# A change to a kernel

A Trainium2 kernel in Tile. Each change is traced through the code before it is run; then its result is given, and at the end why.

## The inputs

The reference program's inputs, by name, type and shape:

~~~text
x: float32 [4, 512, 512]
ctx_2048: float32 [4, 64, 512]
itok_Sx4_0_63: int32 [512, 4]
g_xattn: float32 [2]
g_ffn: float32 [2]
L0_xattn_desc_router: float32 [64, 512]
L0_xattn_W_q: float32 [512, 512]
L0_xattn_b_q: float32 [512]
L0_ffn_gate_w: float32 [32, 512]
L0_ffn_bias: float32 [32]
L0_ffn_w_gate: float32 [32, 256, 512]
L0_ffn_w_up: float32 [32, 256, 512]
L0_ffn_w_down: float32 [32, 512, 256]
L0_ffn_sg: float32 [256, 512]
L0_ffn_su: float32 [256, 512]
L0_ffn_sd: float32 [512, 256]
L1_ffn_router_w: float32 [8, 512]
L1_ffn_gate_w: float32 [8, 512, 352]
L1_ffn_up_w: float32 [8, 512, 352]
L1_ffn_down_w: float32 [8, 352, 512]
L1_ffn_s_gate_w: float32 [512, 704]
L1_ffn_s_gate_b: float32 [704]
L1_ffn_s_up_w: float32 [512, 704]
L1_ffn_s_up_b: float32 [704]
L1_ffn_s_down_w: float32 [704, 512]
L1_ffn_s_down_b: float32 [512]
~~~

## The kernel

This version passes the check below. Parts that the changes do not touch are left out, as marked.

~~~python
import math
from contextlib import ExitStack
import concourse.bass as bass
import concourse.tile as tile
from concourse import mybir
from concourse._compat import with_exitstack
from concourse.masks import make_identity
F32 = mybir.dt.float32
I32 = mybir.dt.int32
AF = mybir.ActivationFunctionType
ALU = mybir.AluOpType
AX = mybir.AxisListType
PSUM = bass.MemoryType.PSUM
DRAM = bass.MemoryType.DRAM
P = 128
B, S, D = 4, 512, 512
T = B * S
NT = T // P
TB = S // P
DC = D // P
N = 64
KSET = 4
HEADS = 16
HD = D // HEADS
E0, K0, I0, CAP = 32, 6, 256, 192
SCALE0 = 1.5
# ... lines 27 to 45 stand in the diff
f2 h0 t0 j t0*2 f2 m2 h0 m2 t0*2 m2*3 n1 h1 e0 h1*2 g0*2 h1*3 t1 r0 t1*2 h1*2 e0*2 t1 e0 t1*2 r0 e0 r0 t1*2
# ... lines 47 to 55 stand in the diff
PLACE = {t: (g, j) for g, ts in enumerate(GROUPS) for j, t in enumerate(ts)}
EPS = 1e-5
BIG = 3.0e38
SENT = -3.3e38
HIT = 3.3e38
EXP = [1.000000032258689, 0.4999999419164143, 0.16666430800008777, 0.041668004726484326,
       0.008374195651311374, 0.0013843606757282282]
# ... lines 63 to 73 left out
):
    nc = tc.nc
    V, A, G, PE = nc.vector, nc.scalar, nc.gpsimd, nc.tensor
    const = ctx.enter_context(tc.tile_pool(name="const", bufs=1))
    dram = ctx.enter_context(tc.tile_pool(name="dram", bufs=1, space=DRAM))
    sm = ctx.enter_context(tc.tile_pool(name="sm", bufs=2))
    work = ctx.enter_context(tc.tile_pool(name="work", bufs=2))
# ... lines 81 to 87 stand in the diff
    y4_dram = dram.tile([2 * T, D], F32, name="y4_dram")
    xs = [const.tile([P, D], F32, name=f"x{t}") for t in range(NT)]
    lnT = [const.tile([P, DC, S], F32, name=f"lnT{g}") for g in range(B)]
    descT_sb = const.tile([P, DC, N], F32, name="descT_sb")
    nc.sync.dma_start(out=descT_sb, in_=descT)
    wq_sb = []
    for ec in range(DC):
        wq = work.tile([P, D], F32, name=f"wq{ec}", tag="row", bufs=NROW)
        nc.sync.dma_start(out=wq, in_=w_q[ec * P : (ec + 1) * P, :])
        wq_sb.append(wq)
# ... lines 98 to 109 left out
    for g in range(B):
        if g % 2 == 0:
            for h in range(2):
                nc.sync.dma_start(out=lnT[g + h], in_=xT[g + h])
        for t in GROUPS[g]:
            nc.sync.dma_start(out=xs[t], in_=x[t * P : (t + 1) * P, :])
# ... lines 116 to 128 left out
    G.affine_select(
        out=tri, in_=ones, compare_op=ALU.is_gt, fill=0.0, base=0,
        pattern=[[1, P]], channel_multiplier=-1,
# ... lines 132 to 134 left out
    tokid = const.tile([P, NT], I32, name="tokid")
    G.iota(tokid, pattern=[[P, NT]], base=0, channel_multiplier=1)
    tok1 = const.tile([P, NT], F32, name="tok1")
    G.tensor_scalar(tok1, tokid, 1.0, None, ALU.add)
    scope12 = ExitStack()
    sm12 = scope12.enter_context(tc.tile_pool(name="sm12", bufs=1))
    tri1 = sm12.tile([P, P], F32, name="tri1")
    G.tensor_tensor(tri1, tri, ident, ALU.add)
    ident2 = sm12.tile([P, N], F32, name="ident2")
    G.tensor_tensor(ident2, ident[:, :N], ident[:, N:], ALU.add)
    iota_i = sm12.tile([P, N], I32, name="iota_i")
    G.iota(iota_i, pattern=[[1, N]], base=0, channel_multiplier=0)
    iota_f = sm12.tile([P, N], F32, name="iota_f")
# ... lines 148 to 158 stand in the diff
    G.memset(odd[:, :, 2], 1.0)
    expert_i = sm12.tile([P, NQ, 3], I32, name="expert_i")
    G.iota(expert_i, pattern=[[2, NQ], [0, 3]], base=0, channel_multiplier=0)
    expert = const.tile([P, NQ, 3], F32, name="expert")
    G.tensor_copy(expert, expert_i)
    G.tensor_tensor(expert, expert, odd, ALU.add)
# ... lines 165 to 176 stand in the diff
    flat0 = wall.rearrange("p w n -> p (w n)")
    wbuf0 = [flat0[:, w * W0 : (w + 1) * W0] for w in range(NW0)]
    def rsqrt_near(y, w, a):
        q = w[1]
        V.tensor_scalar(y.bitcast(I32), a.bitcast(I32), -0.5, 1597463007.0, ALU.mult, ALU.add)
        V.tensor_tensor(w[0], y, y, ALU.mult)
        V.tensor_tensor(w[0], w[0], a, ALU.mult)
# ... lines 184 to 195 left out
    def exp_parts(e, c, m, q):
# ... lines 197 to 199 left out
        V.tensor_scalar(m, m, magic, None, ALU.subtract)
# ... lines 201 to 211 left out
    def transposed(dst, src, name, part=slice(0, P)):
# ... lines 213 to 225 left out
    before = ExitStack()
    ENG = mybir.EngineType
    before.enter_context(tc.manual_schedule(engines={ENG.PE, ENG.DVE, ENG.Activation}))
    inv_sqrt_d = 1.0 / math.sqrt(D)
    NP = 2 * TB
    def tiles2(p):
        return [GROUPS[2 * p + a][k] for k in range(B) for a in range(2)]
    zero = work.tile([P, D], F32, name="zero", tag="row", bufs=NROW)
    G.memset(zero, 0.0)
# ... lines 235 to 241 stand in the diff
    itok_f = sm12.tile([P, TB, KSET], F32, name="itok_f")
    V.tensor_copy(itok_f, itok_sb)
    mask, bm = chain[:, 0, :].rearrange("p (g n) -> p g n", n=N), sm12.tile([P, TB, N], F32, name="bm")
    hit = chain[:, 1:5, :].rearrange("p a n -> p (a n)").rearrange("p (k g n) -> p k g n", k=KSET, n=N)
    for k in range(KSET):
        G.tensor_tensor(
            hit[:, k], iota_f[:, None, :].to_broadcast([P, TB, N]),
            itok_f[:, :, k : k + 1].to_broadcast([P, TB, N]), ALU.subtract,
# ... lines 250 to 253 left out
    V.tensor_scalar(bm, mask, 1.0, BIG, ALU.subtract, ALU.mult)
# ... lines 255 to 266 left out
    msum = sm12.tile([P, 1], F32, name="msum")
    mrow = work.tile([P, D], F32, name="mrow", tag="sg")
    A.activation(mrow, pm, AF.Identity, accum_out=msum)
    V.tensor_scalar(msum, msum, -1.0 / D, None, ALU.mult)
    V.tensor_scalar(mrow, mrow, msum, None, ALU.add)
    bq_desc = sm12.tile([1, N], F32, name="bq_desc")
# ... lines 273 to 277 left out
    mT = sm12.tile([P, DC, N], F32, name="mT")
    A.copy(mT, pmt[:, :DC, :])
    V.scalar_tensor_tensor(
        mask, pmt[:, None, DC, :].to_broadcast([P, TB, N]), inv_sqrt_d, mask, ALU.mult, ALU.mult
    )
    V.tensor_tensor(bm, bm, mask, ALU.add)
    s1 = sm12.tile([P, NP, N + 6], F32, name="s1")
    G.memset(s1[:, :, N:], SENT)
    v1, rep1 = [sm12.tile([P, NP, 8], F32, name=n) for n in ("v1", "rep1")]
    G.memset(rep1, SENT)
    PARTS = [[0], [1], [2, 3]]
# ... lines 289 to 291 left out
    def look1(u):
        n = len(tiles1(u))
        s6 = sm12.tile([P, n, 6], F32, name=f"s61_{u}", tag=f"s61_{u}")
        mv = stats1[u] = sm12.tile([P, n, 2], F32, name=f"mv1_{u}", tag=f"mv1_{u}")
        for j, t in enumerate(tiles1(u)):
            V.bn_stats(s6[:, j, :], xs[t])
            V.bn_aggr(mv[:, j, :], s6[:, j, :])
            yield
    def score1(p):
        pss = ps.tile([P, S], F32, name=f"pss{p}", tag="g")
        for c in range(DC):
            for a in range(2):
                PE.matmul(
                    pss[a * N : (a + 1) * N, :], lhsT=mT[:, c, :], rhs=lnT[2 * p + a][:, c, :],
# ... lines 306 to 308 left out
        sT = work.tile([P, S], F32, name=f"sT{p}", tag="sg")
# ... lines 310 to 314 left out
    def pick1(u):
        na = len(PARTS[u])
        n = B * na
        a = sm12.tile([P, 3, n], F32, name=f"a1_{u}", tag="a1", bufs=2)
# ... lines 319 to 324 left out
        p, a0 = divmod(PARTS[u][0], 2)
        V.tensor_tensor(
            sv, scores1[p].rearrange("p k (a n) -> p a k n", n=N)[:, a0 : a0 + na],
            rs.rearrange("p (a k) -> p a k", a=na)[:, :, :, None].to_broadcast([P, na, B, N]), ALU.mult,
        )
        g = PARTS[u][0]
        V.tensor_tensor(sv, sv, bm[:, g : g + na, None, :].to_broadcast([P, na, B, N]), ALU.add)
# ... lines 332 to 334 left out
        V.tensor_tensor(d, v[:, :, 1], v[:, :, 0], ALU.subtract)
# ... lines 336 to 341 left out
        wa = wa1[u] = sm12.tile([P, n, N], F32, name=f"wa{u}", tag=f"wa{n}")
        V.tensor_tensor(wa, s[:, :, :N], v[:, :, 0:1].to_broadcast([P, n, N]), ALU.is_equal)
        V.tensor_tensor(wa, wa, r[:, :, None].to_broadcast([P, n, N]), ALU.max)
# ... lines 345 to 347 left out
    norms2 = [sm12.tile([P, 5, NP], F32, name=f"n2_{p}") for p in range(2)]
    def mix1(u):
        na = len(PARTS[u])
        p, off = divmod(PARTS[u][0], 2)
# ... lines 352 to 357 left out
        wT = work.tile([P, 2, 2, P], F32, name=f"wT{u}", tag="xnT", bufs=3)
        A.copy(wT[:, :na], pw)
        yield
        def sums(kk, a):
            for r in range(2):
# ... lines 363 to 366 left out
                h = slice(r * N, (r + 1) * N)
                PE.matmul(po, lhsT=wT[h, a, kk, :], rhs=ctx_sb[h, kk, :], start=True, stop=True)
                V.scalar_tensor_tensor(
                    xs[t], po, gates1[u][:, j : j + 1], xs[t], ALU.mult, ALU.add, accum_out=a5[:, 4, i : i + 1]
# ... lines 371 to 373 left out
        def squares(i):
            t = tiles2(p)[i]
            sq = work.tile([P, S], F32, name=f"sq{t}", tag="sg")
            A.activation(sq, xs[t], AF.Square, bias=a5[:, 0, i : i + 1], accum_out=a5[:, 1, i : i + 1])
        for h in range(na):
# ... lines 379 to 382 left out
            means(slice(some[0], some[-1] + 1, some[1] - some[0]))
# ... lines 384 to 386 left out
    def cols(t):
        g, j = PLACE[t]
        return lnT[g][:, :, j * P : (j + 1) * P]
    def norm2(p):
        nm, ss, va, nb, _ = [norms2[p][:, j, :] for j in range(5)]
# ... lines 392 to 397 left out
    def rows2_(p):
        rs, nb = norms2[p]
        for j, t in enumerate(tiles2(p)):
            h = hs[t] = work.tile([P, D], F32, name=f"h{t}", tag="row", bufs=NROW)
            if p == 0:
                A.activation(h, xs[t], AF.Identity, bias=nb[:, j : j + 1], scale=rs[:, j : j + 1])
            else:
                V.tensor_scalar(h, xs[t], rs[:, j : j + 1], nb[:, j : j + 1], ALU.mult, ALU.add)
            nc.sync.dma_start(out=h_dram[t * P : (t + 1) * P, :D], in_=h)
            yield
    def turn2(p):
        for t in tiles2(p):
            transposed(cols(t), hs.pop(t), f"pth{t}")
            yield
    lgs = {}
    def logits2(p):
        pl = ps.tile([P, S], F32, name=f"pl{p}", tag="u")
        for c in range(DC):
            for a in range(2):
                PE.matmul(
                    pl[a * E0 : (a + 1) * E0, :], lhsT=gate0_sb[:, c, :], rhs=lnT[2 * p + a][:, c, :],
# ... lines 419 to 421 left out
        lT = work.tile([P, S], F32, name=f"lT{p}", tag="sg")
# ... lines 423 to 426 left out
        lgs[p] = sm12.tile([P, NP * E0], F32, name=f"lg{p}", tag="lg", bufs=2)
        A.copy(lgs[p], plt.rearrange("p k e -> p (k e)"))
        yield
    s2 = sm12.tile([P, NP, E0 + 2], F32, name="s2")
    G.memset(s2[:, :, E0:], SENT)
    v2, rep2 = [sm12.tile([P, NP, 8], F32, name=n) for n in ("v2", "rep2")]
    G.memset(rep2, SENT)
    sel2 = sm12.tile([P, B, TB, E0], F32, name="sel2")
    rows2 = sm12.tile([P, B, TB, E0], F32, name="rows2")
    G.memset(rows2[:, :, 0, :], 0.0)
    def gate2(p):
        lg, (w, u, z, c, m, q, _) = lgs[p], [chain[:, j, :] for j in range(7)]
# ... lines 439 to 458 left out
        V.tensor_tensor(s2[:, :, :E0], sc, bias0_sb[:, None, :].to_broadcast([P, NP, E0]), ALU.add)
        mr = flat[:, 3 * NP * E0 :][:, : NP * (E0 + 2)].rearrange("p (j e) -> p j e", e=E0 + 2)
        top_picks(s2, K0, E0, v2, rep2, mr)
        sel = sel2[:, :, 2 * p : 2 * p + 2, :]
        V.tensor_scalar(
            sel, mr.rearrange("p (k a) e -> p k a e", a=2)[:, :, :, :E0], HIT, None, ALU.is_equal
        )
        if p == 0:
            V.tensor_copy(rows2[:, :, 1, :], sel2[:, :, 0, :])
            V.tensor_tensor(rows2[:, :, 2, :], sel2[:, :, 0, :], sel2[:, :, 1, :], ALU.add)
        else:
            V.tensor_tensor(rows2[:, :, 3, :], rows2[:, :, 2, :], sel2[:, :, 2, :], ALU.add)
        yield
        sc4 = sc.rearrange("p (k a) e -> p k a e", a=2)
        V.tensor_tensor(sc4, sc4, sel, ALU.mult)
        r = sm12.tile([P, NP], F32, name=f"r2_{p}", tag="r2")
        V.tensor_reduce(r, sc, AX.X, ALU.add)
        V.reciprocal(r, r)
        V.tensor_scalar(r, r, SCALE0, gf[:, 0:1], ALU.mult, ALU.mult)
        wts = sm12.tile([P, B, 2, E0], F32, name=f"wts{p}", tag="wts")
        V.tensor_tensor(
            wts.rearrange("p k a e -> p (k a) e"), sc, r[:, :, None].to_broadcast([P, NP, E0]), ALU.mult
# ... lines 481 to 485 left out
    def load_w0(w, wgu_d, wd_d):
        wgu = wbuf0[w % NW0][:, : 2 * DC * I0].rearrange("p (c i) -> p c i", c=DC)
        wd = wbuf0[w % NW0][:, 2 * DC * I0 :].rearrange("p (c d) -> p c d", d=D)
# ... lines 489 to 496 left out
    def shared0(g, wgu, wd, early):
        it = work.tile([P, I0 // P, S], F32, name=f"it0s_{g}", tag="it")
        for ic in range(I0 // P):
            pg = ps.tile([P, S], F32, name=f"pg0s_{g}_{ic}", tag="g")
            pu = ps.tile([P, S], F32, name=f"pu0s_{g}_{ic}", tag="u")
            for i0, p_ in ((0, pg), (I0, pu)):
                for c in range(DC):
                    PE.matmul(
                        p_, lhsT=wgu[:, c, i0 + ic * P : i0 + (ic + 1) * P], rhs=lnT[g][:, c, :],
# ... lines 506 to 508 left out
            sg = work.tile([P, 512], F32, name=f"sg0s_{g}_{ic}", tag="sg")
# ... lines 510 to 518 left out
        for j, t in enumerate(GROUPS[g]):
            po = ps.tile([P, D], F32, name=f"po0s_{t}", tag="o")
            if early:
                PE.matmul(po, lhsT=ident, rhs=xs[t], start=True, stop=False)
# ... lines 523 to 527 left out
            if early:
                A.copy(xs[t], po)
            else:
                V.tensor_tensor(xs[t], po, xs[t], ALU.add)
            yield
    def run(steps):
        for _ in steps:
            pass
    def filler():
        while True:
            pj = ps_t.tile([P, DC, P], F32, name="pj", tag="pt")
            PE.matmul(pj.rearrange("p c t -> p (c t)"), lhsT=ones, rhs=ctx_sb[:, 0, :], start=True, stop=True)
            yield
    def in_steps(order, does):
        does = does | {"j": filler()}
        for what in order.split():
            what, _, n = what.partition("*")
            for _ in range(int(n or 1)):
                next(does[what])
        for what, steps in does.items():
            assert what == "j" or next(steps, None) is None
    upto = sm12.tile([P, B + 1, E0], F32, name="upto")
    G.memset(upto[:, 0, :], 0.0)
    row_sum = sm12.tile([P, B, E0], F32, name="row_sum")
    look2 = const.tile([P, NT2], I32, name="look2")
    tok2 = const.tile([P, NT2], F32, name="tok2")
    slots2 = slot_no.rearrange("p q r -> p (q r)")
    get2 = const.tile([P, NT2], I32, name="get2")
    rows_of = const.tile([P, NT, 8], I32, name="rows_of")
    key2, kept2 = [
        chain[:, j : j + 2, :].rearrange("p a n -> p (a n)").rearrange("p (t e) -> p t e", e=E0) for j in (2, 4)
    ]
    prior = rows2.rearrange("p k j e -> p (k j) e")
    def count2():
        V.tensor_tensor(row_sum, rows2[:, :, 3, :], sel2[:, :, 3, :], ALU.add)
        for k in range(B):
            V.tensor_tensor(upto[:, k + 1, :], upto[:, k, :], row_sum[:, k, :], ALU.add)
        V.tensor_tensor(rows2, rows2, upto[:, :B, None, :].to_broadcast([P, B, TB, E0]), ALU.add)
        yield
        ptot = ps.tile([P, NT, E0], F32, name="ptot", tag="g")
        PE.matmul(ptot[:, : NT - 1, :], lhsT=ones, rhs=prior[:, 1:, :], start=True, stop=True)
        PE.matmul(ptot[:, NT - 1, :], lhsT=ones, rhs=upto[:, B, :], start=True, stop=True)
        yield
        pcnt = ps.tile([P, B, P], F32, name="pcnt", tag="u")
        for k in range(B):
            PE.matmul(pcnt[:, k, :], lhsT=sel2[:, k, :, :], rhs=tri1, start=True, stop=False)
            PE.matmul(pcnt[:, k, :], lhsT=rows2[:, k, :, :], rhs=ones, start=False, stop=True)
        counts = work.tile([P, B, P], F32, name="counts", tag="row", bufs=NROW)
        A.copy(counts, pcnt)
        nc.sync.dma_start(out=cnt_dram[: NT * E0, :].rearrange("(k p) t -> p k t", p=P), in_=counts)
        yield
        ppos = ps.tile([P, NT, E0], F32, name="ppos", tag="o")
        PE.matmul(ppos, lhsT=tri, rhs=sel2.rearrange("p k j e -> p (k j) e"), start=True, stop=False)
        PE.matmul(ppos, lhsT=ones, rhs=prior, start=False, stop=True)
# ... lines 582 to 590 stand in the diff
            V.scalar_tensor_tensor(
                lookf[p_, :, r], in_tile[p_, h, s_::2], float(E0), expert[p_, :, r], ALU.mult, ALU.add
            )
        V.tensor_copy(look2, lookf.rearrange("p q r -> p (q r)"))
        V.scalar_tensor_tensor(
            tok2, lookf.rearrange("p q r -> p (q r)"), float(P // E0), neg4e.rearrange("p q r -> p (q r)"),
# ... lines 597 to 612 stand in the diff
    for p in range(2):
        does |= {f"b{p}": score1(p), f"n{p}": norm2(p), f"h{p}": rows2_(p), f"t{p}": turn2(p), f"g{p}": logits2(p)}
        does |= {f"r{p}": gate2(p), f"e{p}": shared0(p, *ws0, True)}
    for u in range(len(PARTS)):
        does |= {f"c{u}": look1(u), f"f{u}": pick1(u), f"m{u}": mix1(u)}
    in_steps(FIRST_ORDER, does)
    before.close()
# ... lines 620 to 640 left out
    def parts0(i):
        q, r = divmod(i, 3)
        if r == 1:
            return [(slice(0, HC), 2 * q), (slice(HC, P), 2 * q + 1)]
        return [(slice(0, P), 2 * q + r // 2)]
    def weights0(e):
        weights[e] = load_w0(1 + e, wgu0[e], wd0[e])
    FIND = [range(0, 2), range(2, 4)] + [range(i, i + 4) for i in range(4, NT2, 4)]
    found = {}
    def find0(k):
        found[k] = work.tile([P, 4, P], F32, name=f"found{k}", tag="xn")
        for j, i in enumerate(FIND[k]):
            G.indirect_dma_start(
# ... lines 654 to 657 left out
                bounds_check=(NT + 1) * E0 - 1,
# ... lines 659 to 661 left out
    def count0(k):
        c, n, f = slice(FIND[k][0], FIND[k][-1] + 1), len(FIND[k]), found.pop(k)
        V.tensor_tensor(f[:, :n], f[:, :n], slots2[:, c, None].to_broadcast([P, n, P]), ALU.is_le)
        tok = tok2[:, c]
        ct = sm.tile([P, 4], F32, name=f"ct{k}", tag="ct")
        V.tensor_reduce(ct[:, :n], f[:, :n], AX.X, ALU.add)
        V.tensor_tensor(tok, tok, ct[:, :n], ALU.add)
        V.tensor_scalar(get2[:, c], tok, float(T - 1), None, ALU.min)
    def get0(i):
        rows0[i] = work.tile([P, D + E0], F32, name=f"xb{i}", tag="row", bufs=NROW)
        G.indirect_dma_start(
# ... lines 673 to 676 left out
            bounds_check=T - 1,
            oob_is_err=False,
        )
    xbTs = [lnT[q][:, :, : 3 * P] for q in range(2)]
    H0 = P + HC
    def in0(i):
        q, r = divmod(i, 3)
        xb = rows0.pop(i)
        transposed(xbTs[q % 2][:, :, r * P : (r + 1) * P], xb, f"ptb{i}")
        share[i] = sm.tile([P, 1], F32, name=f"share{i}", tag="share", bufs=8)
        for p_, e in parts0(i):
            V.tensor_copy(share[i][p_, :], xb[p_, D + e : D + e + 1])
    def up0(e):
        q, s_ = divmod(e, 2)
        x_ = xbTs[q % 2][:, :, s_ * H0 : (s_ + 1) * H0]
        two = [ps.tile([P, 2, H0], F32, name=f"{n}{e}", tag=n) for n in "gu"]
        for a, p_ in enumerate(two):
            for ic in range(2):
                for c in range(DC):
                    PE.matmul(
                        p_[:, ic, :], lhsT=weights[e][0][:, c, a * I0 + ic * P : a * I0 + (ic + 1) * P],
                        rhs=x_[:, c, :], start=(c == 0), stop=(c == DC - 1),
                    )
        sg = work.tile([P, 2, H0], F32, name=f"sgb{e}", tag="sg")
        A.activation(sg, two[0], AF.Silu)
        its[e] = work.tile([P, 2, H0], F32, name=f"itb{e}", tag="it")
        V.tensor_tensor(its[e], two[1], sg, ALU.mult)
    def down0(i):
        po = ps.tile([P, D], F32, name=f"pob{i}", tag="o")
        for ic in range(I0 // P):
            for p_, e in parts0(i):
                n = p_.stop - p_.start
                at = (P if e % 2 == 0 else 0) if n < P else (0 if e % 2 == 0 else HC)
                PE.matmul(
                    po[p_, :], lhsT=its[e][:, ic, at : at + n], rhs=weights[e][1][:, ic, :],
                    start=(ic == 0), stop=(ic == I0 // P - 1),
                )
        y = work.tile([P, D], F32, name=f"y{i}", tag="row", bufs=NROW)
        V.tensor_scalar(y, po, share.pop(i), None, ALU.mult)
        return y
    def mean3(b):
        pmn = ps.tile([P, D], F32, name=f"pmn{b}", tag="o")
        h = slice(b % 2 * N, (b % 2 + 1) * N)
        PE.matmul(pmn, lhsT=inv_n[h, :], rhs=ctx_sb[h, b // 2, :], start=True, stop=True)
        for t in range(b * TB, (b + 1) * TB):
            n = N if t % TB == TB - 1 else P
            V.scalar_tensor_tensor(xs[t][:n, :], pmn[:n, :], gx[:n, 1:2], xs[t][:n, :], ALU.mult, ALU.add)
# ... lines 724 to 734 left out
    k2 = sm12.tile([P, NT, 8], F32, name="k2")
    for t in range(NT):
        V.max(out=k2[:, t, :], in_=key2[:, t, :])
    V.tensor_scalar(rows_of, k2, -1.0, zrow[:, 0, 0:1], ALU.mult, ALU.add)
    some = [t for t in range(NT) if FETCH[t] < K0]
    over = sm12.tile([P, len(some)], F32, name="over")
    for j, t in enumerate(some):
        V.tensor_scalar(over[:, j : j + 1], k2[:, t, FETCH[t] : FETCH[t] + 1], 0.0, None, ALU.is_gt)
    beyond = const.tile([P, 1], I32, name="beyond")
    mean3(0)
    mean3(1)
    count0(2)
    get0(4)
    get0(5)
# ... lines 749 to 754 stand in the diff
        k = (i + 6) // 4 + 1
        if i % 4 == 2 and k < len(FIND):
            count0(k)
            find = find0(k + 1) if k + 1 < len(FIND) else iter(())
        if i + 6 < NT2:
            get0(i + 6)
        next(find, None)
        y = down0(i)
        e = 2 * q + NW0 - 1 + r
        if r and e < E0:
# ... lines 765 to 771 stand in the diff
            pov = ps.tile([P, len(some)], F32, name="pov", tag="o")
            PE.matmul(pov, lhsT=ones, rhs=over, start=True, stop=True)
            n_over = sm12.tile([P, 1], F32, name="n_over")
            V.tensor_reduce(n_over, pov, AX.X, ALU.add)
            V.tensor_copy(beyond, n_over)
    in0(0)
    in0(1)
# ... lines 779 to 789 stand in the diff
        after0(i)
# ... lines 791 to 805 stand in the diff
    sel4 = [c4.tile([P, T2, E1], F32, name=f"sel4_{i}") for i in range(2)]
    for i in range(2):
        G.memset(s4[i][:, :, E1:], SENT)
        G.memset(rep4[i], SENT)
    prior4 = c4.tile([P, NT + 1, E1], F32, name="prior4")
    G.memset(prior4[:, 0, :], 0.0)
    base_i = c4.tile([P, E1], I32, name="base_i")
    G.iota(base_i, pattern=[[-T, E1]], base=E1 * T, channel_multiplier=0)
    base4 = c4.tile([P, E1], F32, name="base4")
    G.tensor_copy(base4, base_i)
    ent = c4.tile([P, NT, 2, 2], F32, name="ent")
    ent_i = c4.tile([P, NT, 2], I32, name="ent_i")
    for i in range(2):
        for k in range(2):
            g, g2 = TURN[2 * i : 2 * i + 2]
            G.iota(
                ent_i[:, i * T2 : (i + 1) * T2, k].rearrange("p (g j) -> p g j", g=2),
                pattern=[[(g2 - g) * P, 2], [TB * P, TB]], base=1 + k * T + g * P, channel_multiplier=1,
# ... lines 824 to 826 left out
    for h in range(2):
        G.affine_select(
            out=cmask[h * N : (h + 1) * N, :], in_=ones[h * N : (h + 1) * N, :N], compare_op=ALU.is_ge,
            fill=0.0, base=0, pattern=[[-1, N]], channel_multiplier=1,
# ... lines 831 to 839 left out
    G.iota(
        tile_i[:, :NTS].rearrange("p (k w) -> p k w", w=NW), pattern=[[1, NTS // NW], [NTS // NW, NW]],
        base=0, channel_multiplier=0,
    )
    G.iota(tile_i[:, NTS:], pattern=[[1, NT4 - NTS]], base=NTS, channel_multiplier=0)
    stats4 = [c4.tile([P, 3, TB], F32, name=f"st4_{g}") for g in range(B)]
    def look4(t):
        g, j = PLACE[t]
        V.tensor_scalar(stats4[g][:, 1, j : j + 1], stats4[g][:, 0, j : j + 1], -1.0 / D, None, ALU.mult)
        sq = work.tile([P, D], F32, name=f"sq4_{t}", tag="xn")
# ... lines 850 to 880 stand in the diff
        V.tensor_scalar(a[:, 0, :], stats4[g][:, 2, :], 1.0 / D, EPS, ALU.mult, ALU.add)
        rs = rsqrt(a[:, 0, :], TB, f"ln4_{tag}")
        V.tensor_tensor(a[:, 1, :], stats4[g][:, 1, :], rs, ALU.mult)
        return rs, a[:, 1, :]
    rows4n = {}
    def norm4(g):
        rs, nb = scales4(g, f"d{g}")
        for j, t in enumerate(GROUPS[g]):
            yield
            rows4n[t] = work.tile([P, D], F32, name=f"xn4_{t}", tag="row", bufs=NROW)
            A.activation(rows4n[t], xs[t], AF.Identity, bias=nb[:, j : j + 1], scale=rs[:, j : j + 1])
            nc.sync.dma_start(out=h4_dram[t * P : (t + 1) * P, :], in_=rows4n[t])
        yield
    def turn_in4(g):
        for t in GROUPS[g]:
            transposed(cols(t), rows4n.pop(t), f"pt4_{t}")
            yield
    def logits4(g):
        pl = ps.tile([P, S], F32, name=f"pl4_{g}", tag="u")
        for c in range(DC):
            PE.matmul(pl[32 * c : 32 * c + 32, :], lhsT=gate1p[:, c, :], rhs=lnT[g][:, c, :], start=True, stop=True)
        lT = work.tile([P, S], F32, name=f"lT4_{g}", tag="xn")
# ... lines 903 to 907 left out
        def take():
            i, h = divmod(TURN.index(g), 2)
            h = slice(h * TB, (h + 1) * TB)
            s, v8, rep, mr, sel = [v[i][:, h] for v in (s4, v84, rep4, mr4, sel4)]
# ... lines 912 to 917 left out
            V.tensor_scalar(sel, mr[:, :, :E1], HIT, None, ALU.is_equal)
            n = TURN.index(g) * TB
            for j in range(TB):
                V.tensor_tensor(prior4[:, n + j + 1, :], prior4[:, n + j, :], sel[:, j, :], ALU.add)
# ... lines 922 to 927 left out
    def route4(i):
        pos = places4(i)
        yield
        s, v8, sel = s4[i], v84[i], sel4[i]
        key = sm4.tile([P, T2, E1], F32, name=f"key4_{i}", tag="key4", bufs=1)
        V.scalar_tensor_tensor(
            key, pos, -1.0, base4[:, None, :].to_broadcast([P, T2, E1]), ALU.mult, ALU.add
        )
        V.tensor_tensor(key, key, sel, ALU.mult)
        k8 = sm4.tile([P, T2, 8], F32, name=f"k84_{i}", tag="k84", bufs=1)
# ... lines 938 to 940 left out
        V.tensor_scalar(slot, k8[:, :, 0:2], -1.0, float(E1 * T), ALU.mult, ALU.add)
        yield
        p = sm4.tile([P, T2, E1], F32, name=f"p4_{i}", tag="p4", bufs=1)
        a = sm4.tile([P, T2, E1], F32, name=f"a4_{i}", tag="a4", bufs=1)
        V.tensor_tensor(a, s[:, :, :E1], v8[:, :, 0:1].to_broadcast([P, T2, E1]), ALU.subtract)
        exp_neg(p.rearrange("p t e -> p (t e)"), a.rearrange("p t e -> p (t e)"), T2 * E1, "d")
        yield
        V.tensor_tensor(p, p, sel, ALU.mult)
        r = sm4.tile([P, T2], F32, name=f"r4_{i}", tag="r4")
        V.tensor_reduce(r, p, AX.X, ALU.add)
        V.reciprocal(r, r)
        V.tensor_scalar(r, r, gf[:, 1:2], None, ALU.mult)
        V.tensor_tensor(p, p, r[:, :, None].to_broadcast([P, T2, E1]), ALU.mult)
        yield
        for k in range(2):
            V.tensor_tensor(a, key, k8[:, :, k : k + 1].to_broadcast([P, T2, E1]), ALU.is_equal)
            V.tensor_tensor(a, a, p, ALU.mult)
            V.tensor_reduce(ent[:, i * T2 : (i + 1) * T2, k, 1], a, AX.X, ALU.add)
        yield
        for n in range(T2):
            for k in range(2):
                d = G.indirect_dma_start(
# ... lines 963 to 966 left out
                    bounds_check=E1 * T - 1,
                    oob_is_err=False,
                )
                tc.declare_no_dep(d.ins, group="slot4", reason="slots are distinct")
                tc.add_to_no_dep_group("slot4", d.ins)
            if n % 2:
                yield
    gb_sb = c4.tile([P, 2, 3], F32, name="gb_sb")
    ub_sb = c4.tile([P, 2, 3], F32, name="ub_sb")
# ... lines 976 to 994 stand in the diff
    inv_sqrt_hd = 1.0 / math.sqrt(HD)
    queries = []
    def query3():
        rs, nb = scales4(B - 1, "q")
        for j, t in enumerate(GROUPS[B - 1]):
            q = work.tile([P, D], F32, name=f"q{t}", tag="row", bufs=NROW)
            A.activation(q, xs[t], AF.Identity, bias=nb[:, j : j + 1], scale=rs[:, j : j + 1])
            queries.append(q)
    def stage3(pair):
        bs = pairs3[pair]
        last = GROUPS[B - 1][2 * pair : 2 * pair + 2]
        qs = queries[2 * pair : 2 * pair + 2]
        qT2 = work.tile([P, 2, DC, N], F32, name=f"qT{pair}", tag="xnT", bufs=3)
        qTs = [qT2[:, j] for j in range(2)]
# ... lines 1009 to 1015 stand in the diff
        kbs, vbs = zip(*[kv3[b] for b in bs])
        for half in range(2):
            pq = ps.tile([P, 8, N], F32, name=f"pq{pair}_{half}", tag="gu"[half])
            for j, b in enumerate(bs):
                for cc in range(2):
                    c = 2 * half + cc
# ... lines 1022 to 1025 left out
            pqs.append(pq)
        yield
        for half, pq in enumerate(pqs):
            V.scalar_tensor_tensor(
                at[:, 8 * half : 8 * half + 8, :], pq, inv_sqrt_hd,
                cmask[:, None, :].to_broadcast([P, 8, N]), ALU.mult, ALU.mult,
            )
        V.tensor_tensor(at, at, cneg[:, None, :].to_broadcast([P, HEADS, N]), ALU.add)
        mx = sm.tile([P, HEADS], F32, name=f"mx{pair}", tag="mx")
        V.tensor_reduce(mx, at, AX.X, ALU.max)
        V.tensor_tensor(at, at, mx[:, :, None].to_broadcast([P, HEADS, N]), ALU.subtract)
        A.activation(at, at, AF.Exp)
        yield
        V.tensor_reduce(mx, at, AX.X, ALU.add)
        V.reciprocal(mx, mx)
        V.tensor_tensor(at, at, mx[:, :, None].to_broadcast([P, HEADS, N]), ALU.mult)
        yield
        for half in range(2):
            pt = ps_t.tile([P, 4, P], F32, name=f"pta{pair}_{half}", tag="pt")
            for r in range(4):
                h0 = 8 * half + 2 * r
                PE.transpose(pt[:, r, :], at[:, h0 : h0 + 2, :].rearrange("p h k -> p (h k)"), ident)
            A.copy(aT[:, 4 * half : 4 * half + 4, :], pt)
        pas = []
        for j, b in enumerate(bs):
            pa = ps.tile([P, D], F32, name=f"pa{b}", tag="o")
            for r in range(HEADS // 2):
                PE.matmul(
                    pa[N:P, r * 2 * HD : (r + 1) * 2 * HD],
                    lhsT=aT[:, r, j * N : (j + 1) * N], rhs=vbs[j][:, r, :, :], start=True, stop=True,
                )
            pas.append(pa)
        yield
        for t, pa in zip(last, pas):
            g, j = PLACE[t]
            V.scalar_tensor_tensor(
                xs[t][N:, :], pa[N:, :], gx[N:, 1:2], xs[t][N:, :], ALU.mult, ALU.add,
                accum_out=stats4[g][N:, 0, j : j + 1],
            )
            look4(t)
        yield
    def shared4(u, w, g, wd2=None):
        wgu, wd = views_s4(u, w)
        it = work.tile([P, 3, S], F32, name=f"it1_{u}_{g}", tag="it")
        for ic in range(3):
            pg = ps.tile([P, S], F32, name=f"pg1_{u}_{g}_{ic}", tag="g")
            pu = ps.tile([P, S], F32, name=f"pu1_{u}_{g}_{ic}", tag="u")
            parts = [(slice(0, P), slice(0, S))]
            if u == 0 and ic == 2:
                parts = [(slice(h * N, (h + 1) * N), slice(h * S // 2, (h + 1) * S // 2)) for h in range(2)]
            n = S // len(parts)
            i = slice(ic * P, min(ic * P + P, IS[u]))
            for a, p_ in enumerate((pg, pu)):
                for c in range(DC):
                    for m, k in parts:
                        PE.matmul(
                            p_[m, :n], lhsT=wgu[:, a, c, i], rhs=lnT[g][:, c, k], start=(c == 0), stop=(c == DC - 1)
                        )
            yield
            sg = work.tile([P, S], F32, name=f"sg1_{u}_{g}_{ic}", tag="sg")
# ... lines 1086 to 1090 left out
        for j in range(TB // 2):
            two = (j, j + TB // 2)
            pos = [ps.tile([P, D], F32, name=f"po1_{u}_{g}_{k}", tag="o") for k in two]
            for po, k in zip(pos, two):
                last = 2 if u == 0 else 3
                for ic in range(last):
# ... lines 1097 to 1100 left out
            if u == 0:
                for h, po in enumerate(pos):
                    h = slice(h * N, (h + 1) * N)
                    PE.matmul(po, lhsT=it[h, 2, j * P : (j + 1) * P], rhs=wd[h, 2, :], start=False, stop=True)
            for po, k in zip(pos, two):
                t = GROUPS[g][k]
                V.scalar_tensor_tensor(xs[t], po, gf[:, 1:2], xs[t], ALU.mult, ALU.add)
                if u == 1:
                    nc.sync.dma_start(out=out[t * P : (t + 1) * P, :], in_=xs[t])
                yield
    def gather(out_, src, idx, n):
        G.indirect_dma_start(
# ... lines 1113 to 1116 left out
            bounds_check=n - 1,
# ... lines 1118 to 1127 left out
    def plan4():
        total4 = ps.tile([P, E1], F32, name="total4", tag="o")
        PE.matmul(total4, lhsT=ones, rhs=prior4[:, NT, :], start=True, stop=True)
# ... lines 1131 to 1133 left out
        ntl, first = plan[:, 0, :], plan[:, 1, :]
        V.tensor_scalar(ntl, total4, 1.0 / P, 0.5 - 1.0 / (2 * P), ALU.mult, ALU.add)
        V.tensor_scalar(ntl, ntl, magic, magic, ALU.add, ALU.subtract)
        V.memset(first, 0.0)
        for e in range(1, E1):
            V.tensor_tensor(first[:, e : e + 1], first[:, e - 1 : e], ntl[:, e - 1 : e], ALU.add)
# ... lines 1140 to 1145 left out
        V.tensor_scalar(eid, tile_f, first[:, 1:2], None, ALU.is_ge)
        for e in range(2, E1):
            V.scalar_tensor_tensor(eid, tile_f, first[:, e : e + 1], eid, ALU.is_ge, ALU.add)
        yield
        used_f = c4.tile([P, 1], F32, name="used_f")
        V.tensor_tensor(used_f, first[:, E1 - 1 :], ntl[:, E1 - 1 :], ALU.add)
# ... lines 1152 to 1154 left out
        V.tensor_scalar(eid, eid, float(P), part_f, ALU.mult, ALU.add)
        V.scalar_tensor_tensor(wrow, same, float(4 * E1 * P), eid, ALU.mult, ALU.add)
        yield
        V.tensor_scalar(ntl, ntl, -1.0, float(T // P), ALU.mult, ALU.add)
        column, more = tile_f, c4.tile([P, NT4], F32, name="more")
        for e in range(1, E1):
            V.tensor_scalar(more, tile_c, first[:, e : e + 1], ntl[:, e - 1 : e], ALU.is_ge, ALU.mult)
# ... lines 1162 to 1166 left out
        G.dma_start(out=tab4, in_=slot_dram.rearrange("(c p) k -> c p k", p=P))
# ... lines 1168 to 1174 left out
        V.tensor_scalar(gatf, slots[:, 0, :], 1.0, 1.0, ALU.max, ALU.subtract)
        V.tensor_scalar(putf, gatf, float(T), -float(T), ALU.is_ge, ALU.mult)
        V.tensor_tensor(gat4, gatf, putf, ALU.add)
        yield
        V.tensor_scalar(putf, slots[:, 0, :], 0.0, float(4 * T), ALU.is_equal, ALU.mult)
# ... lines 1180 to 1183 left out
    def logs(g):
        lg = logits4(g)
        next(lg)
        yield
        take = next(lg)
# ... lines 1189 to 1212 left out
    d4 = ctx.enter_context(tc.tile_pool(name="d4", bufs=1))
# ... lines 1214 to 1220 left out
    def rows4(i):
        xrs[i] = work.tile([P, D], F32, name=f"xr{i}", tag="row", bufs=NROW)
        gather(xrs[i], h4_dram, gat4[:, i : i + 1], T)
    def in4(i):
        xrTs[i] = work.tile([P, DC, P], F32, name=f"xrT{i}", tag="xnT", bufs=3)
        x32 = work.tile([P, DC, B4, 32], F32, name=f"x32_{i}", tag="row", bufs=NROW)
        A.copy(x32, xrs.pop(i).rearrange("p (r c d) -> p c r d", r=B4, c=DC))
        transposed(xrTs[i], x32.rearrange("p c r d -> p (c r d)"), f"ptr{i}")
    def pair_rows4(i):
        rp = d4.tile([P, 2, D], F32, name=f"rp{i}", tag="rp", bufs=3)
        for j in range(2):
            gather(rp[:, j, :], h4_dram, gat4[:, i + j : i + j + 1], T)
        q = d4.tile([P, 2, B4, P], F32, name=f"q{i}", tag="q", bufs=2)
# ... lines 1234 to 1240 left out
    def in4_blocks(i):
        xrTs[i] = work.tile([P, DC, P], F32, name=f"xrT{i}", tag="xnT", bufs=3)
        V.transpose(
            out=xrTs[i].rearrange("p c (a t) -> p a c t", a=B4),
            in_=xqs.pop(i).rearrange("p a (c t) -> p a c t", t=32),
        )
    def up4(i):
        (wgu, _), xbT = views4(at4[i]), xrTs.pop(i)
        pg = ps.tile([P, I1], F32, name=f"pgr{i}", tag="g")
        pu = ps.tile([P, I1], F32, name=f"pur{i}", tag="u")
        for a, p_ in enumerate((pg, pu)):
            for c in range(DC):
                PE.matmul(p_, lhsT=xbT[:, c, :], rhs=wgu[:, a, c, :], start=(c == 0), stop=(c == DC - 1))
        sg = work.tile([P, 512], F32, name=f"sgr{i}", tag="sg")
# ... lines 1255 to 1266 left out
    def down4(i):
        (_, wd), it = views4(at4[i]), its.pop(i)
# ... lines 1269 to 1271 left out
        yr = work.tile([P, D], F32, name=f"yr{i}", tag="row", bufs=NROW)
        V.tensor_tensor(yr, po, half_db, ALU.add)
        d = G.indirect_dma_start(
# ... lines 1275 to 1278 left out
            bounds_check=2 * T - 1,
            oob_is_err=False,
        )
        tc.declare_no_dep(d.ins, group="y4", reason="rows are distinct")
        tc.add_to_no_dep_group("y4", d.ins)
    after = [shared4(1, W5, g, wd2) for g in range(B)]
# ... lines 1285 to 1314 left out
    for _ in range(3):
# ... lines 1316 to 1327 left out
            yr = work.tile([P, D], F32, name=f"y4_{t}_{k}", tag="row", bufs=NROW)
            nc.sync.dma_start(out=yr, in_=y4_dram[k * T + t * P : k * T + (t + 1) * P, :])
            V.tensor_tensor(xs[t], xs[t], yr, ALU.add)
    for steps in after:
# ... lines 1332 to 1396 left out
def kernel(**inputs):
# ... lines 1398 to 1401 left out
    for name, a in _host_layout(inputs).items():
        arrays[f"in_{name}_dram"] = a
        args.append(
            nc.dram_tensor(f"in_{name}_dram", a.shape, mybir.dt.from_np(a.dtype), kind="ExternalInput").ap()
        )
    args.append(nc.dram_tensor("out_0_dram", (T, D), F32, kind="ExternalOutput").ap())
# ... lines 1408 to 1411 left out
~~~

## The check

Each version is built for the chip and then run in the instruction-level simulator with its race detector on. The run must end, and the outputs must be finite and agree with the reference within bounds. A version can fail by a data race, a semaphore race, a deadlock, NaN or inf, wrong values, a read of memory that it has not written, or a refusal by the build. The simulator fills memory that was never written with NaN and refuses most reads of bytes that still belong to an earlier tile. Tile gives a tile its slot at its first write; tiles of one tag take their slots in the order in which the code first writes them, while other ready work may be reordered; a deadlock over slots is found when the kernel is built.

## Change 1, to the kernel above

~~~diff
--- before.py
+++ after.py
@@ -27,19 +27,20 @@
 LIMIT0 = 10.0
 HC = CAP - P
 NT2 = 3 * E0 // 2
-NSLOT = E0 * CAP
+YS = 2 * CAP + 1
+NS = E0 // 2 * YS
 E1, I1 = 8, 352
 NT4 = (2 * T + E1 * (P - 1)) // P
 NTS = 2 * T // P + E1 // 2
 NCOL4 = E1 * T // P
-FETCH = [K0] * 9 + [5, 4, 3, 3, 3, 2, 2]
+ALL = 9
+FETCH = [K0] * ALL + [5, 4, 3, 3, 3, 2, 2]
 NROW = 9
 ORDER = """
-e2 k e2 s e2*2 s*4 e2*2 s*4 e3 s k s e3 s e2 s e2 s*4 e3*2 s*2 n2 s*2 e3 s e3 n2*2 t2 s e3 n2*2 s e3 s t2*3 l2
-s*8 d2 s*3 d2 l2*2 q s*2 d2 s d2 a0 s d2*2 s*2 a0 a1 s a0 d2*2 s*4 d2 a0*2 d2 s*2 a0 s k a1 s*7 n0*4 s t0*2 n0
-t0*2 a1 l0 s l0 s*2 d0 l0 s r0 a1 s*3 d0 a1*2 n3 s r0 d0*2 s*2 d0 n3*3 s r0 n3 s d0 r0 s d0 t3 d0 t3 s*5 n1
-t3*2 r0*4 n1 d0 n1*3 l3 t1*4 l3 l1*2 l3 d3 r0 l1 d0 r1 p r1*3 d3*2 r1 d3*3 r1*4 p d3 p*4 w d1 d3 w d1 d3*2
-d1*3 p*2 d1*4 p d1
+e3 k*3 s*9 e3*2 s*7 e3 s*2 e3 s e3 s e3 s e3 s e2 s q s*3 e2 n0 a0 a1 e2 s*6 n0*4 s*3 e2 t0*4 a0 l0 s*3 a0
+e2*2 s*2 e2*2 a1 a0 n1 s*2 a1 l0 d0 n1*4 d0 s*2 l0 a0 t1*4 l1 d0 s*4 a0 a1 s*4 n2 d0 l1 a1 d0 l1 d0 a1 n2*4 d0*2
+n3 d0*2 t2*4 l2 n3*4 d1 r0*2 d1 l2*2 t3*4 l3 d1 r0 l3*2 d1*2 r1 p r0*2 d1 r1 p d1*2 r0*4 r1 d1*2 r1*2 d2 p d2 p*2
+d2 r1*4 d2*3 w*2 p d2*4 d3 p d3 p*2 d3*8
 """
 FIRST_ORDER = """
 c0*4 c1*2 b0*2 f0 c1 f0*2 m0 c1 f1 j m0*2 b1 c2*2 f1 j f1 c2 m1*2 b1 m1 c2 j c2*4 n0 h0 t0 h0*3 f2 h0 t0*2 h0
@@ -47,9 +48,13 @@
 g1*2 e0 r0*2 r1*4 o e1 e0 j e1*2 e0 o*2 e1 j o e1 r1 o e1*3 o*2
 """
 NYK = 7
+AHEAD = [3, 7, 0, 4, 8, 6, 2, 5, 1]
+NAHEAD = 30
+LATE = "3 7 11 11 15 0 0 4 4 4 8 8 3 7 11 15 8 12 12 12 5 5 5 1 1 1 9 9 9 9 9 13 13 13 6 6 2 2 10 10 10 14 2 6 10 14"
 NW = 3
 NW0 = 4
 WROW = 2 * DC * I1
+FROM = 41
 IS = [2 * P + P // 2, 3 * P]
 GROUPS = [[TB * b + g for b in range(B)] for g in range(TB)]
 EARLY = 2
@@ -81,7 +86,7 @@
     ps_t = ctx.enter_context(tc.tile_pool(name="ps_t", bufs=2, space=PSUM))
     ps = ctx.enter_context(tc.tile_pool(name="ps", bufs=2, space=PSUM))
     h_dram = dram.tile([T, D + E0], F32, name="h_dram")
-    y_dram = dram.tile([NSLOT + P, D], F32, name="y_dram")
+    y_dram = dram.tile([NS + P, D], F32, name="y_dram")
     cnt_dram = dram.tile([(NT + 1) * E0, P], F32, name="cnt_dram")
     h4_dram = dram.tile([T, D], F32, name="h4_dram")
     slot_dram = dram.tile([E1 * T, 2], F32, name="slot_dram")
@@ -148,11 +153,11 @@
     G.tensor_copy(iota_f, iota_i)
     NQ = NT2 // 3
     slot_no = const.tile([P, NQ, 3], F32, name="slot_no")
-    for r in range(3):
+    for r, way, first, p_ in ((0, 1, -1, slice(0, P)), (1, 1, P - 1, slice(0, HC)), (1, -1, 2 * P, slice(HC, P)), (2, -1, P, slice(0, P))):
         G.tensor_scalar(
-            slot_no[:, :, r], tok1[:, 0:1].to_broadcast([P, NQ]), -1.0 + (P if r == 1 else 0), None, ALU.add
-        )
-    G.tensor_scalar(slot_no[HC:, :, 1], slot_no[HC:, :, 1], -float(HC), None, ALU.add)
+            slot_no[p_, :, r], tok1[p_, 0:1].to_broadcast([p_.stop - p_.start, NQ]), float(way), float(first),
+            ALU.mult, ALU.add,
+        )
     odd = const.tile([P, NQ, 3], F32, name="odd")
     G.memset(odd, 0.0)
     G.memset(odd[HC:, :, 1], 1.0)
@@ -165,12 +170,12 @@
     neg4e = const.tile([P, NQ, 3], F32, name="neg4e")
     G.tensor_scalar(neg4e, expert, -float(P // E0), None, ALU.mult)
     zrow_i = sm12.tile([P, NQ, 2], I32, name="zrow_i")
-    G.iota(zrow_i, pattern=[[-3 * P, NQ], [-2 * P, 2]], base=NSLOT, channel_multiplier=1)
+    G.iota(zrow_i, pattern=[[-YS, NQ], [-2 * CAP, 2]], base=NS, channel_multiplier=1)
     zrow = sm12.tile([P, NQ, 2], F32, name="zrow")
     G.tensor_copy(zrow, zrow_i)
-    back = sm12.tile([P, NQ, 2], F32, name="back")
-    G.memset(back, 0.0)
-    G.memset(back[:, :, 1], float(CAP))
+    way = sm12.tile([P, NQ, 2], F32, name="way")
+    G.memset(way, -1.0)
+    G.memset(way[:, :, 1], 1.0)
     wall = const.tile([P, NW, WROW + 3 * D], F32, name="wall")
     wbuf = [wall[:, w, :] for w in range(NW)]
     W0 = 2 * DC * I0 + I0 // P * D
@@ -235,7 +240,8 @@
     full = sm12.tile([E0, P], F32, name="full")
     G.memset(full, float(4 * T))
     nc.sync.dma_start(out=cnt_dram[NT * E0 :, :], in_=full)
-    nc.sync.dma_start(out=y_dram[NSLOT:, :], in_=zero)
+    nc.sync.dma_start(out=y_dram[NS:, :], in_=zero)
+    nc.sync.dma_start(out=y_dram[:NS, :].rearrange("(q r) d -> r q d", r=YS)[CAP], in_=zero[:NQ, :])
     nc.sync.dma_start(out=slot_dram.rearrange("(c p) k -> c (p k)", p=P), in_=zero[:, : 2 * P])
     chain = sm12.tile([P, 7, NP * E0], F32, name="chain")
     flat = chain.rearrange("p a n -> p (a n)")
@@ -582,9 +588,14 @@
         yield
         ended = flat[:, : NT * E0]
         in_tile = sm12.tile([P, 2, E0], F32, name="in_tile")
-        for h in range(2):
-            V.tensor_scalar(ended, ptot.rearrange("p t e -> p (t e)"), slot_no[:, 0, h : h + 1], None, ALU.is_le)
-            V.tensor_reduce(in_tile[:, h, :], ended.rearrange("p (t e) -> p e t", e=E0), AX.X, ALU.add)
+        for s_ in range(2):
+            V.tensor_scalar(
+                ended.rearrange("p (t e) -> p t e", e=E0)[:, :, s_::2], ptot[:, :, s_::2],
+                slot_no[:, 0, 2 * s_ : 2 * s_ + 1], None, ALU.is_le,
+            )
+        V.tensor_reduce(in_tile[:, 0, :], ended.rearrange("p (t e) -> p e t", e=E0), AX.X, ALU.add)
+        V.tensor_scalar(ended, ptot.rearrange("p t e -> p (t e)"), slot_no[:, 0, 1:2], None, ALU.is_le)
+        V.tensor_reduce(in_tile[:, 1, :], ended.rearrange("p (t e) -> p e t", e=E0), AX.X, ALU.add)
         yield
         lookf = sm12.tile([P, NQ, 3], F32, name="lookf")
         for r, h, s_, p_ in ((0, 0, 0, slice(0, P)), (2, 0, 1, slice(0, P)), (1, 1, 0, slice(0, HC)), (1, 1, 1, slice(HC, P))):
@@ -597,16 +608,15 @@
             ALU.mult, ALU.add,
         )
         yield
-        back_, zrow_ = [
-            v.rearrange("p q s -> p (q s)")[:, None, :].to_broadcast([P, NT, E0]) for v in (back, zrow)
+        way_, zrow_ = [
+            v.rearrange("p q s -> p (q s)")[:, None, :].to_broadcast([P, NT, E0]) for v in (way, zrow)
         ]
-        V.scalar_tensor_tensor(key2, ppos, float(P), back_, ALU.is_ge, ALU.mult)
-        V.tensor_tensor(key2, key2, ppos, ALU.subtract)
-        V.scalar_tensor_tensor(
-            kept2, ppos, float(CAP), sel2.rearrange("p k j e -> p (k j) e"), ALU.is_lt, ALU.mult
-        )
+        sel = sel2.rearrange("p k j e -> p (k j) e")
+        V.scalar_tensor_tensor(key2, ppos, float(CAP), way_, ALU.min, ALU.mult)
         V.tensor_tensor(key2, key2, zrow_, ALU.add)
-        V.tensor_tensor(key2, key2, kept2, ALU.mult)
+        V.scalar_tensor_tensor(kept2[:, ALL:], ppos[:, ALL:], float(CAP), sel[:, ALL:], ALU.is_lt, ALU.mult)
+        V.tensor_tensor(key2[:, :ALL], key2[:, :ALL], sel[:, :ALL], ALU.mult)
+        V.tensor_tensor(key2[:, ALL:], key2[:, ALL:], kept2[:, ALL:], ALU.mult)
         yield
     ws0 = load_w0(0, wsgu0, wsd0)
     does = {"o": count2()}
@@ -749,6 +759,13 @@
     find = find0(3)
     next(find)
     next(find)
+    stored = []
+    def late(i, n):
+        if i >= FROM:
+            for _ in range(n):
+                if len(coming) == NYK - 1:
+                    add4()
+                ask4(i)
     def after0(i):
         nonlocal find, ws0
         q, r = divmod(i, 3)
@@ -765,7 +782,15 @@
             weights0(e)
         elif r and e == E0:
             ws0 = load_w0(1 + E0, wsgu0, wsd0)
-        nc.sync.dma_start(out=y_dram[i * P : (i + 1) * P, :], in_=y)
+        for n in range(0, P, HC if r == 1 else P):
+            at = q * YS + r * P + (n > 0 or r == 2) + n
+            m = HC if r == 1 else P
+            d = nc.sync.dma_start(out=y_dram[at : at + m, :], in_=y[n : n + m, :])
+            stored.append((i, d.ins))
+            for f, last in asked:
+                if i > last:
+                    tc.declare_no_dep(d.ins, f, reason="the rows fetched lie below")
+        late(i, 3)
         if i in (5, 11):
             mean3(2 + i // 6)
         if i == 17:
@@ -779,11 +804,13 @@
     up0(0)
     in0(2)
     weights0(NW0 - 1)
-    for q in range(E0 // 2):
+    asked, coming = [], []
+    def pair0(q):
         i = 3 * q
         if q:
             after0(i - 1)
         up0(2 * q + 1)
+        late(i - 1, 2)
         if i + 3 < NT2:
             in0(i + 3)
             in0(i + 4)
@@ -791,15 +818,16 @@
         after0(i + 1)
         if i + 3 < NT2:
             up0(2 * q + 2)
+            late(i + 1, 2)
             in0(i + 5)
-    after0(NT2 - 1)
+    for q in range(FROM // 3):
+        pair0(q)
     scope12.close()
     c4 = ctx.enter_context(tc.tile_pool(name="c4", bufs=1))
     sm4 = ctx.enter_context(tc.tile_pool(name="sm4", bufs=2))
     scope3 = ExitStack()
     between = scope3.enter_context(tc.tile_pool(name="between", bufs=1))
-    TURN = [2, 0, 3, 1]
-    FIRST = [6, 2, 14, 10, 3, 11, 15, 7, 0, 4, 8, 12, 5, 1, 9, 13]
+    TURN = [0, 1, 2, 3]
     T2 = 2 * TB
     s4, mr4 = [[c4.tile([P, T2, E1 + 6], F32, name=f"{n}_{i}") for i in range(2)] for n in ("s4", "mr4")]
     v84, rep4 = [[c4.tile([P, T2, 8], F32, name=f"{n}_{i}") for i in range(2)] for n in ("v84", "rep4")]
@@ -850,31 +878,50 @@
         A.activation(
             sq, xs[t], AF.Square, bias=stats4[g][:, 1, j : j + 1], accum_out=stats4[g][:, 2, j : j + 1]
         )
-    def fetch(t, k):
-        yk = between.tile([P, D], F32, name=f"yk{t}_{k}", tag="yk", bufs=NYK)
-        G.indirect_dma_start(
+    def fetch(t, k, pool, tag, bufs):
+        yk = pool.tile([P, D], F32, name=f"yk{t}_{k}", tag=tag, bufs=bufs)
+        d = G.indirect_dma_start(
             out=yk,
             out_offset=None,
             in_=y_dram[:, :],
             in_offset=bass.IndirectOffsetOnAxis(ap=rows_of[:, t, k : k + 1], axis=0),
-            bounds_check=NSLOT + P - 1,
+            bounds_check=NS + P - 1,
             oob_is_err=False,
         )
-        return yk
+        return yk, d.ins
+    def open_after(i):
+        q, r = divmod(i, 3)
+        return 2 * (NQ - 1 - q) + (2, 1, 0)[r]
+    ready = [min(i for i in range(NT2) if open_after(i) < K0 - k) for k in range(K0)]
+    todo = [(t, k) for k in range(K0) for t in AHEAD][:NAHEAD]
+    for t in map(int, LATE.split()):
+        todo.append((t, sum(t == t_ for t_, _ in todo)))
+    assert sorted(todo) == [(t, k) for t in range(NT) for k in range(FETCH[t])]
+    def ask4(i):
+        if todo:
+            t, k = todo.pop(0)
+            last = ready[k] if t < ALL else NT2 - 1
+            assert i >= last
+            yk, f = fetch(t, k, between, "yk", NYK)
+            for j, d in stored:
+                if j > last:
+                    tc.declare_no_dep(f, d, reason="the rows fetched lie below")
+            asked.append((f, last))
+            coming.append((t, k, yk))
+    def add4():
+        t, k, yk = coming.pop(0)
+        g, j = PLACE[t]
+        if k < FETCH[t] - 1:
+            V.tensor_tensor(xs[t], xs[t], yk, ALU.add)
+        else:
+            V.scalar_tensor_tensor(
+                xs[t], xs[t], 1.0, yk, ALU.mult, ALU.add, accum_out=stats4[g][:, 0, j : j + 1]
+            )
+            look4(t)
     def sums4():
-        todo = [(t, k) for t in FIRST for k in range(FETCH[t])]
-        coming = [fetch(*todo[n]) for n in range(NYK)]
-        for n, (t, k) in enumerate(todo):
-            g, j = PLACE[t]
-            if k < FETCH[t] - 1:
-                V.tensor_tensor(xs[t], xs[t], coming.pop(0), ALU.add)
-            else:
-                V.scalar_tensor_tensor(
-                    xs[t], xs[t], 1.0, coming.pop(0), ALU.mult, ALU.add, accum_out=stats4[g][:, 0, j : j + 1]
-                )
-                look4(t)
-            if n + NYK < len(todo):
-                coming.append(fetch(*todo[n + NYK]))
+        while coming:
+            add4()
+            ask4(NT2 - 1)
             yield
     def scales4(g, tag):
         a = sm4.tile([P, 2, TB], F32, name=f"va4_{tag}", tag="va4", bufs=3)
@@ -976,19 +1023,28 @@
     nc.sync.dma_start(out=gb_sb, in_=sgb1)
     nc.sync.dma_start(out=ub_sb, in_=sub1)
     def keys3(b):
-        kb = between.tile([P, DC, 4, N], F32, name=f"kb{b}", tag="kb", bufs=2)
-        vb = between.tile([P, HEADS // 2, 2, HD], F32, name=f"vb{b}", tag="vb", bufs=2)
+        if b < 2:
+            kb = between.tile([P, DC, 4, N], F32, name=f"kb{b}", tag="kb", bufs=2)
+            vb = between.tile([P, HEADS // 2, 2, HD], F32, name=f"vb{b}", tag="vb", bufs=2)
+        else:
+            w = wbuf0[0][:, b % 2 * W0 // 2 :][:, : W0 // 2]
+            kb = w[:, : DC * 4 * N].rearrange("p (c h n) -> p c h n", h=4, n=N)
+            vb = w[:, DC * 4 * N :].rearrange("p (g h d) -> p g h d", h=2, d=HD)
         nc.sync.dma_start(out=kb, in_=kblk[b])
         nc.sync.dma_start(out=vb, in_=vblk[b])
         return kb, vb
+    spare = [lnT[3], wbuf0[2][:, : DC * S].rearrange("p (c s) -> p c s", s=S)]
     pairs3 = [(2 * pair, 2 * pair + 1) for pair in range(2)]
     kv3 = {}
+    for q in range(FROM // 3, NQ):
+        pair0(q)
+    after0(NT2 - 1)
     loop.close()
     by_hand.close()
     with tc.If(nc.values_load(beyond[0:1, :], min_val=0, max_val=P * NT) > 0):
         for t in some:
             for k in range(FETCH[t], K0):
-                V.tensor_tensor(xs[t], xs[t], fetch(t, k), ALU.add)
+                V.tensor_tensor(xs[t], xs[t], fetch(t, k, work, "row", NROW)[0], ALU.add)
     by_hand.enter_context(tc.manual_schedule(engines={ENG.PE, ENG.DVE}))
     cneg = c4.tile([P, N], F32, name="cneg")
     V.tensor_scalar(cneg, cmask, 1.0, 10000.0, ALU.subtract, ALU.mult)
@@ -1009,7 +1065,7 @@
         for qT, q, t in zip(qTs, qs, last):
             transposed(qT, q, f"ptq{t}", part=slice(P - N, P))
         yield
-        at_, aT_ = [lnT[1 + 2 * pair][:, c : c + 2, :] for c in (0, 2)]
+        at_, aT_ = [spare[pair][:, c : c + 2, :] for c in (0, 2)]
         at = at_.rearrange("p c (h k) -> p (c h) k", k=N)
         aT = aT_.rearrange("p c (r m) -> p (c r) m", m=P)
         pqs = []
~~~

### Trace

1. Hunks in order.
 - Constants: YS = 2*192+1 = 385, NS = 16*385 = 6160, ALL = 9, a new `ORDER`, `AHEAD`, `NAHEAD` = 30, `LATE`, FROM = 41. NYK stays 7.
 - `y_dram` becomes [6288, 512].
 - `slot_no` is built from four pieces. `zrow` gets new strides, and `way` replaces `back`.
 - A DMA zeroes row 192 of each pair.
 - `in_tile`, `key2` and `kept2` are rewritten in `count2`.
 - `after0` stores to new rows, declares no-dep pairs and calls `late`. The pair loop becomes `pair0` and is split at q = 13, with `c4` and `between` opened in the gap.
 - `fetch`, `todo`, `ask4`, `add4` and `sums4` are new or rewritten. TURN is [0,1,2,3].
 - `keys3` puts b = 2, 3 in `wbuf0[0]`. `spare` uses lnT[3] and wbuf0[2].

2. Do stored rows equal fetched rows? `rows_of` is NS + p minus the key.
 - Even expert: key = -pos + NS + p - 385q, so the row is 385q + pos.
 - Odd expert: the row is 385q + 384 - pos.
 - Stores: r=0 starts at 385q with slot p. r=1 goes to +128 (slots 128..191) and to +193 (slot 255-p, so p=64 gives 191 and 384-191 = 193). r=2 goes to +257 with slot 127-p, and 384-127 = 257.
 - `slot_no` gives those same numbers: tok1-1, tok1+127, 256-tok1, 128-tok1, where column 0 of tok1 is p+1.
 The layouts agree.

3. Clamped and unselected picks. For tiles below ALL, `ALU.min` with 192 gives row 385q+192 for either parity. The new DMA `[CAP]` zeroes it, and no store covers it (128..191, then 193 on). Unselected picks have key 0 and go to row NS+p, zeroed through `y_dram[NS:, :]`. The smallest selected key is 6160-5775-384+0 = 1, so `V.max` ranks it above 0. Closed.

4. `in_tile`. Even experts compare with `slot_no[:, 0, 0:1]` and odd ones with `2:3`, matching lookf's (0,0,0) and (2,0,1). Column 1 holds both halves' own slots. Each VectorE instruction takes at most one PSUM tensor (`ptot` or `ppos`) beside SBUF operands. The Trainium skill's PSUM page allows at most one, so these are legal.

5. Can an early fetch read a row not yet stored? Pick k of six has 5-k picks in later experts. If it lay in an open expert, at least 6-k experts would be open. `open_after(i) < K0 - k` excludes that: ready = 40, 41, 43, 44, 46, 47. In `ask4` only stores with j > last are released, and in `after0` only those with `i > last`. Tiles from 9 on use last = 47. The claimed reason holds for the rows really fetched.

6. Is `todo` complete? 30 entries ahead: k = 0, 1, 2 for nine tiles, plus k = 3 for tiles 3, 7, 0. `LATE` has 46, and FETCH sums to 54+5+4+3+3+3+2+2 = 76. Per-tile counts also match (9 five times, 10 four times), so the sorted assert holds.

7. How many are asked inside the loop? `late` acts only for i >= 41.
 - q=13: `after0` runs for 38, 39, 40 and `late` is called with 38 and 40. None.
 - q=14: after0(41) 3, late(41,2) 2, after0(42) 3, after0(43) 3, late(43,2) 2. Total 13.
 - q=15: after0(44) 3, late(44,2) 2, after0(45) 3, after0(46) 3. The branch `i + 3 < NT2` is 48 < 48, false. Total 24.
 - after0(47): 3. Total 27.
 Asserts: entry 9 (k=1) is asked at i=43 and entry 18 (k=2) at i=45, both late enough. `if len(coming) == NYK - 1` adds from the seventh ask on, so 21 are added and 6 are pending.

8. What must `sums4` still do? It adds entries 21 to 75, one per `s`: 55 steps. Step n adds entry 20+n. New `ORDER`, line 1: 9+7+2+1+1+1+1+1+3+6+3+3 = 38. Line 2: 2+2+2+4+4 = 14. Sum 52, not 55. The old order holds exactly 76 `s` for its 76 yields, so one `s` is one step there. The driver is in left-out lines, but the diff does not touch it.

9. Does the shortfall reach a consumer? `LATE` starts at entry 30. Last entries: tile 3 at 42, 7 at 43, 11 at 44, 15 at 45, 12 at 49, 13 at 63, 14 at 75.
 - `q` stands after 23 `s`, so entries to 43 are added. `query3` calls `scales4(B - 1, "q")`, reading all four columns of `stats4[3]`. The columns of tiles 11 and 15 are first written by the `accum_out` of their last add and by `look4`, at `s` 24 and 25.
 - First `n0`: after 26 `s`, entries to 46. Tile 12 needs 49.
 - First `n1`: after 40 `s`, entries to 60. Tile 13 needs 63.
 - First `n2`: after 52 `s`, entries to 72. Tiles 6, 10 and 14 need 73, 74, 75.
 The last three are each short by exactly three, consistent with an order written for 30 asks in the loop.

10. Could `q` mean something else? In the old order group 3 ended at add 18+17 = 35 and `q` stood after 36 `s`; old `n1` stood after 76. Both names fit `query3` and `norm4`.

11. Could something else fill `stats4` first? The printed writers are the last add, `look4`, and the accumulator in `stage3`, which comes after `query3`. No memset is printed. `c4` opens after `scope12.close()`, so its bytes may be former sm12 bytes or never written. Tile orders accesses by program order, so a write coded later becomes a write after read and cannot supply the value. `V.tensor_scalar(a[:, 0, :], stats4[g][:, 2, :], ...)` thus reads unwritten columns.

12. Remaining places. shared0 of group 3 takes 8 steps (the e0 count in `FIRST_ORDER`), all before `s` 22, where tile 3 ends, so its sum includes them. Late `ws0` is slot 33%4 = 1, clear of `wbuf0[0]` and `wbuf0[2]`. Slots 0 and 2 last held experts 31 and 29, whose reads Tile orders before the new writes. The `yk` ring holds at most 7 in flight against 7 buffers. The form `declare_no_dep(a, b)` cannot be tested on the printed lines.

13. Weighing. Row layout, early-fetch bound and asserts hold. The step counts do not: the loop adds 21 where the order needs 24, so `query3` takes statistics of tiles 11 and 15 before any write, on every schedule. The forecast is a read of unwritten or stale memory. The same fault could surface as NaN, and an unseen completeness check in the driver could stop the build earlier.

Verdict before the run: it reads memory that it has not written, or goes out of bounds (chance of passing: 10 in 100).

### Result

The version read memory that it had not written, or went out of bounds.

~~~text
RuntimeError: Attempt to read data for sbuf tensor st4_3_2823 (id: 389) accessed memory that's potentially conflicting with
  - chain_206 (line 246, id: 60)
~~~

## Trying a fix

Step 9 found this: `st4_3` in the message is `stats4[3]`, read by `query3`, and `chain` is the former sm12 tile whose bytes it took. Thirty asks, as `NAHEAD` suggests, must precede `sums4`; three more after `after0(NT2 - 1)` leave 52 steps for 52 `s`.

~~~diff
--- before.py
+++ after.py
@@ -1040,4 +1040,5 @@
         pair0(q)
     after0(NT2 - 1)
+    late(NT2 - 1, 3)
     loop.close()
     by_hand.close()
~~~

With 30 asks and 24 adds before `sums4`, step n adds entry 23+n: tile 15 ends at `s` 22 before `q`, tile 12 at 26, tile 13 at 40, tile 14 at 52. The last adds of group 3 come directly after the matching `e3` steps. The ring still holds at most seven, and entries 27 to 29 pass the assert. What remains is a fault hidden so far, in the `declare_no_dep` pairs or the reused buffers. Chance of passing: 82 in 100.

The patched version passed the check.

The run confirms that the read of `st4_3` is gone and that the `declare_no_dep` pairs and reused buffers raise no fault in this check; the patched version was not run on a chip. The patch cures the fault and keeps the whole change. It gives up only the placing of three asks and adds among the steps of `ORDER`. "must precede" is too strong: three more `s` before `q` would also do. That the last adds of group 3 follow "the matching `e3` steps" guesses at the yields of `shared0` in left-out lines. A stricter assert in `in_steps` could at most refuse such an order, if the driver runs `ORDER` through it; it would not supply the missing adds.

## Why change 1 failed

The deciding rule comes from the message: the simulator refuses most reads of bytes that still belong to an earlier tile. Before the change `sums4` did every add itself, one for each `s`, so `q` stood behind the last add of every tile in its group. By the code a chip would be harmed (not run): the query rows would be scaled by stale statistics, and `xs[11]` and `xs[15]` would lack their last addend.

The trace in hindsight. Steps 7 to 9 decided it, and both runs agree with their counts. The first result settles step 11's doubt "former sm12 bytes or never written": they were bytes of `chain`. Step 8 leaned on a driver call in left-out lines, and the results bear it out. Step 13's "unseen completeness check" was a guess. The printed assert in `in_steps`, `next(steps, None) is None`, also accepts a generator that has steps left and yields None, so it would miss leftover steps if that driver runs `ORDER`. Step 12's doubt about the form `declare_no_dep(a, b)` is settled: the failing version got past those calls, and the patched version keeps them and passes with the race detector on. That supports step 5's bound for the check's inputs but does not prove it for others.

To carry over. When part of a generator's work moves into an earlier loop and a hand-written step order is renewed, count the work done in the loop plus the steps in the order against the total, and check at each consumer which entry was finished last. A check such as `next(steps, None) is None` does not prove that a generator yielding None is exhausted.
